# Cross-attention loop: evacuation of the transposed context tokens divided between the Scalar and Vector engines

A Trainium2 kernel in raw Bass, reviewed for correctness before it was run.

## The reference

~~~python
import numpy as np
import jax
import jax.numpy as jnp
def _softmax(x, axis=-1):
    return jax.nn.softmax(x, axis=axis)
def _gelu(x):
    return jax.nn.gelu(x, approximate=True)
def _silu(x):
    return jax.nn.silu(x)
def _sigmoid(x):
    return jax.nn.sigmoid(x)
def _layernorm(x, axis=-1, eps=1e-05):
    m = jnp.mean(x, axis=axis, keepdims=True)
    v = jnp.var(x, axis=axis, keepdims=True)
    return (x - m) / jnp.sqrt(v + eps)
def _scatter_add(tgt, idx, src, axis=0):
    return tgt.at[idx].add(src)
def _segment_sum(src, seg, n):
    return jax.ops.segment_sum(src, seg, n)
kernel_name = 'mk_perceiver_d1_seqx_r4_cb2d18'
def setup_inputs(seed: int=0):
    np.random.seed(seed)
    _w = jnp.asarray
    def _rec_inputs():
        import jax
        import jax.numpy as jnp
        _rk = jax.random.key(seed)
        x = -1.394e-06 + 0.9999 * jax.random.normal(jax.random.fold_in(_rk, 1), (32, 64, 256), jnp.float32)
        _lenS = 64 - jax.random.randint(jax.random.fold_in(_rk, 7), (32,), 0, max(1, 64 // 4) + 1, jnp.int32)
        _lenS2 = 1601 - jax.random.randint(jax.random.fold_in(_rk, 8), (32,), 0, max(1, 1601 // 4) + 1, jnp.int32)
        _ctx_1024P = jax.random.normal(jax.random.fold_in(_rk, 11), (32, 16, 256), jnp.float32)
        _ctx_1024c = jax.random.dirichlet(jax.random.fold_in(_rk, 511), 0.3 * jnp.ones((16,), jnp.float32), (32, 1601))
        _ctx_1024t = jnp.einsum('bsk,bkd->bsd', _ctx_1024c, _ctx_1024P)
        _ctx_1024t = _ctx_1024t * jax.lax.rsqrt(jnp.mean(jnp.square(_ctx_1024t)) + 1e-12) * 0.953939
        ctx_1024 = -0.000392918 + 0.999932 * (_ctx_1024t + 0.3 * jax.random.normal(jax.random.fold_in(_rk, 611), (32, 1601, 256), jnp.float32))
        _validS = jnp.arange(64)[None, :] < _lenS[:, None]
        _validS2 = jnp.arange(1601)[None, :] < _lenS2[:, None]
        _causal = jnp.tril(jnp.ones((64, 64), dtype=bool))
        mask_BxS2_bk0 = jnp.logical_not(jnp.broadcast_to(_validS2[:, :], (32, 1601)))
        return (x, ctx_1024, mask_BxS2_bk0)
    x, ctx_1024, mask_BxS2_bk0 = _rec_inputs()
    def _L0_xattn_setup():
        import jax, jax.numpy as jnp
        import numpy as np
        DIM = 256
        DIM_LATENT = 256
        DIM_HEAD = 64
        INNER = max(DIM, DIM_LATENT)
        HEADS = INNER // DIM_HEAD
        SCALE = DIM_HEAD ** (-0.5)
        LN_EPS = 1e-05
        RMS_EPS = 1e-08
        def layernorm(x, g, b):
            mu = jnp.mean(x, axis=-1, keepdims=True)
            var = jnp.mean(jnp.square(x - mu), axis=-1, keepdims=True)
            return (x - mu) * jax.lax.rsqrt(var + LN_EPS) * g + b
        def rmsnorm(x, gamma):
            n = jnp.linalg.norm(x, axis=-1, keepdims=True) * x.shape[-1] ** (-0.5)
            return x / jnp.maximum(n, RMS_EPS) * gamma
        key = jax.random.key(seed)
        ks = jax.random.split(key, 8)
        b, n, nl = (8, 512, 128)
        x = jax.random.normal(ks[0], (b, n, DIM), dtype=jnp.float32)
        latents = jax.random.normal(ks[1], (b, nl, DIM_LATENT), dtype=jnp.float32)
        mask = jax.random.randint(ks[2], (b, n), 0, 2).astype(bool)
        init = lambda k, shape, fan_in: jax.random.normal(k, shape, jnp.float32) * fan_in ** (-0.5)
        return {'x': x, 'latents': latents, 'mask': mask, 'ln_x_g': jnp.ones((DIM,), jnp.float32), 'ln_x_b': jnp.zeros((DIM,), jnp.float32), 'ln_l_g': jnp.ones((DIM_LATENT,), jnp.float32), 'ln_l_b': jnp.zeros((DIM_LATENT,), jnp.float32), 'q_gamma': jnp.ones((DIM_HEAD,), jnp.float32), 'k_gamma': jnp.ones((DIM_HEAD,), jnp.float32), 'W_q': init(ks[3], (DIM_LATENT, INNER), DIM_LATENT), 'W_kv': init(ks[4], (DIM, 2 * INNER), DIM), 'W_out': init(ks[5], (INNER, DIM_LATENT), INNER), 'b_out': jnp.zeros((DIM_LATENT,), jnp.float32)}
    _L0_xattn_all = _L0_xattn_setup()
    _L0_xattn_in = {k: v for k, v in _L0_xattn_all.items() if k in ('ln_x_g', 'ln_x_b', 'ln_l_g', 'ln_l_b', 'q_gamma', 'k_gamma', 'W_q', 'W_kv', 'W_out', 'b_out')}
    del _L0_xattn_all
    def _L0_attn_setup():
        import jax, jax.numpy as jnp
        import numpy as np
        import math
        NUM_BUCKETS = 32
        MAX_DISTANCE = 128
        N_HEAD = 16
        HEAD_DIM = 64
        HIDDEN = 256
        def _rel_buckets(S):
            half = NUM_BUCKETS // 2
            max_exact = half // 2
            coeff = (half - max_exact) / math.log(MAX_DISTANCE / max_exact)
            pos = jnp.arange(S, dtype=jnp.int32)
            rel = pos[None, :] - pos[:, None]
            arel = jnp.abs(rel)
            base = jnp.where(rel > 0, half, 0)
            distant = max_exact + (jnp.log(jnp.maximum(arel, 1).astype(jnp.float32) / max_exact) * coeff).astype(jnp.int32)
            distant = jnp.minimum(distant, half - 1)
            return base + jnp.where(arel < max_exact, arel, distant)
        key = jax.random.key(seed)
        k1, k2, k3, k4 = jax.random.split(key, 4)
        B, S = (2, 512)
        std = 1.0 / math.sqrt(HIDDEN)
        x = jax.random.normal(k1, (B, S, HIDDEN), dtype=jnp.float32)
        emb_weight = jax.random.normal(k2, (NUM_BUCKETS, N_HEAD), dtype=jnp.float32) * 0.5
        qkv_w = jax.random.normal(k3, (3 * N_HEAD * HEAD_DIM, HIDDEN), dtype=jnp.float32) * std
        o_w = jax.random.normal(k4, (HIDDEN, N_HEAD * HEAD_DIM), dtype=jnp.float32) * std
        return {'x': x, 'emb_weight': emb_weight, 'qkv_w': qkv_w, 'o_w': o_w}
    _L0_attn_all = _L0_attn_setup()
    _L0_attn_in = {k: v for k, v in _L0_attn_all.items() if k in ('emb_weight', 'qkv_w', 'o_w')}
    del _L0_attn_all
    def _L0_ffn_setup():
        import jax, jax.numpy as jnp
        import numpy as np
        D_IN, D_HID = (256, 1024)
        def _ternary(key, shape):
            return jax.random.randint(key, shape, -1, 2).astype(jnp.float32)
        def _tlin(x, w, s):
            return jnp.einsum('bsi,oi->bso', x, w) * s
        key = jax.random.key(seed)
        ks = jax.random.split(key, 12)
        inv = lambda fan: 1.0 / np.sqrt(fan).astype(np.float32)
        return {'x': jax.random.normal(ks[0], (4, 512, D_IN), dtype=jnp.float32), 'w1_w': _ternary(ks[1], (D_HID, D_IN)), 'w1_s': jax.random.uniform(ks[2], (D_HID,), dtype=jnp.float32) * inv(D_IN), 'w2_w': _ternary(ks[3], (D_HID, D_IN)), 'w2_s': jax.random.uniform(ks[4], (D_HID,), dtype=jnp.float32) * inv(D_IN), 'h1_w': _ternary(ks[5], (D_HID, D_HID)), 'h1_s': jax.random.uniform(ks[6], (D_HID,), dtype=jnp.float32) * inv(D_HID), 'h2_w': _ternary(ks[7], (D_HID, D_HID)), 'h2_s': jax.random.uniform(ks[8], (D_HID,), dtype=jnp.float32) * inv(D_HID), 'w3_w': _ternary(ks[9], (D_IN, D_HID)), 'w3_s': jax.random.uniform(ks[10], (D_IN,), dtype=jnp.float32) * inv(D_HID)}
    _L0_ffn_all = _L0_ffn_setup()
    _L0_ffn_in = {k: v for k, v in _L0_ffn_all.items() if k in ('w1_w', 'w1_s', 'w2_w', 'w2_s', 'h1_w', 'h1_s', 'h2_w', 'h2_s', 'w3_w', 'w3_s')}
    del _L0_ffn_all
    return {'x': x, 'ctx_1024': ctx_1024, 'mask_BxS2_bk0': mask_BxS2_bk0, 'L0_xattn_ln_x_g': _L0_xattn_in['ln_x_g'], 'L0_xattn_ln_x_b': _L0_xattn_in['ln_x_b'], 'L0_xattn_ln_l_g': _L0_xattn_in['ln_l_g'], 'L0_xattn_ln_l_b': _L0_xattn_in['ln_l_b'], 'L0_xattn_q_gamma': _L0_xattn_in['q_gamma'], 'L0_xattn_k_gamma': _L0_xattn_in['k_gamma'], 'L0_xattn_W_q': _L0_xattn_in['W_q'], 'L0_xattn_W_kv': _L0_xattn_in['W_kv'], 'L0_xattn_W_out': _L0_xattn_in['W_out'], 'L0_xattn_b_out': _L0_xattn_in['b_out'], 'L0_attn_emb_weight': _L0_attn_in['emb_weight'], 'L0_attn_qkv_w': _L0_attn_in['qkv_w'], 'L0_attn_o_w': _L0_attn_in['o_w'], 'L0_ffn_w1_w': _L0_ffn_in['w1_w'], 'L0_ffn_w1_s': _L0_ffn_in['w1_s'], 'L0_ffn_w2_w': _L0_ffn_in['w2_w'], 'L0_ffn_w2_s': _L0_ffn_in['w2_s'], 'L0_ffn_h1_w': _L0_ffn_in['h1_w'], 'L0_ffn_h1_s': _L0_ffn_in['h1_s'], 'L0_ffn_h2_w': _L0_ffn_in['h2_w'], 'L0_ffn_h2_s': _L0_ffn_in['h2_s'], 'L0_ffn_w3_w': _L0_ffn_in['w3_w'], 'L0_ffn_w3_s': _L0_ffn_in['w3_s']}
def reference(x, ctx_1024, mask_BxS2_bk0, L0_xattn_ln_x_g, L0_xattn_ln_x_b, L0_xattn_ln_l_g, L0_xattn_ln_l_b, L0_xattn_q_gamma, L0_xattn_k_gamma, L0_xattn_W_q, L0_xattn_W_kv, L0_xattn_W_out, L0_xattn_b_out, L0_attn_emb_weight, L0_attn_qkv_w, L0_attn_o_w, L0_ffn_w1_w, L0_ffn_w1_s, L0_ffn_w2_w, L0_ffn_w2_s, L0_ffn_h1_w, L0_ffn_h1_s, L0_ffn_h2_w, L0_ffn_h2_s, L0_ffn_w3_w, L0_ffn_w3_s):
    import jax
    import jax.numpy as jnp
    def _L0_xattn_ref(x, latents, mask, ln_x_g, ln_x_b, ln_l_g, ln_l_b, q_gamma, k_gamma, W_q, W_kv, W_out, b_out):
        import jax, jax.numpy as jnp
        import numpy as np
        DIM = 256
        DIM_LATENT = 256
        DIM_HEAD = 64
        INNER = max(DIM, DIM_LATENT)
        HEADS = INNER // DIM_HEAD
        SCALE = DIM_HEAD ** (-0.5)
        LN_EPS = 1e-05
        RMS_EPS = 1e-08
        def layernorm(x, g, b):
            mu = jnp.mean(x, axis=-1, keepdims=True)
            var = jnp.mean(jnp.square(x - mu), axis=-1, keepdims=True)
            return (x - mu) * jax.lax.rsqrt(var + LN_EPS) * g + b
        def rmsnorm(x, gamma):
            n = jnp.linalg.norm(x, axis=-1, keepdims=True) * x.shape[-1] ** (-0.5)
            return x / jnp.maximum(n, RMS_EPS) * gamma
        b, n, _ = x.shape
        nl = latents.shape[1]
        xn = layernorm(x, ln_x_g, ln_x_b)
        ln = layernorm(latents, ln_l_g, ln_l_b)
        q = ln @ W_q
        kv = jnp.concatenate([xn @ W_kv, ln @ W_kv], axis=1)
        k, v = (kv[..., :INNER], kv[..., INNER:])
        to_heads = lambda t: t.reshape(t.shape[0], t.shape[1], HEADS, DIM_HEAD).transpose(0, 2, 1, 3)
        q, k, v = (to_heads(q), to_heads(k), to_heads(v))
        qn = rmsnorm(q, q_gamma) * SCALE
        kn = rmsnorm(k, k_gamma)
        sim = jnp.einsum('bhid,bhjd->bhij', qn, kn)
        full_mask = jnp.pad(mask, ((0, 0), (0, nl)), constant_values=True)
        neg = -jnp.finfo(sim.dtype).max
        sim = jnp.where(full_mask[:, None, None, :], sim, neg)
        attn = jax.nn.softmax(sim.astype(jnp.float32), axis=-1).astype(sim.dtype)
        out = jnp.einsum('bhij,bhjd->bhid', attn, v)
        out = out.transpose(0, 2, 1, 3).reshape(b, nl, INNER)
        return out @ W_out + b_out
    def _L0_attn_ref(x, emb_weight, qkv_w, o_w):
        import jax, jax.numpy as jnp
        import numpy as np
        import math
        NUM_BUCKETS = 32
        MAX_DISTANCE = 128
        N_HEAD = 16
        HEAD_DIM = 64
        HIDDEN = 256
        def _rel_buckets(S):
            half = NUM_BUCKETS // 2
            max_exact = half // 2
            coeff = (half - max_exact) / math.log(MAX_DISTANCE / max_exact)
            pos = jnp.arange(S, dtype=jnp.int32)
            rel = pos[None, :] - pos[:, None]
            arel = jnp.abs(rel)
            base = jnp.where(rel > 0, half, 0)
            distant = max_exact + (jnp.log(jnp.maximum(arel, 1).astype(jnp.float32) / max_exact) * coeff).astype(jnp.int32)
            distant = jnp.minimum(distant, half - 1)
            return base + jnp.where(arel < max_exact, arel, distant)
        B, S, D = x.shape
        qkv = x @ qkv_w.T
        qkv = qkv.reshape(B, S, 3, N_HEAD, HEAD_DIM)
        q = qkv[:, :, 0].transpose(0, 2, 1, 3)
        k = qkv[:, :, 1].transpose(0, 2, 1, 3)
        v = qkv[:, :, 2].transpose(0, 2, 1, 3)
        bias = emb_weight[_rel_buckets(S)]
        bias = bias.transpose(2, 0, 1)[None]
        scale = HEAD_DIM ** (-0.5)
        scores = jnp.einsum('bhqd,bhkd->bhqk', q, k) * scale + bias
        attn = jax.nn.softmax(scores, axis=-1)
        a = jnp.einsum('bhqk,bhkd->bhqd', attn, v)
        a = a.transpose(0, 2, 1, 3).reshape(B, S, N_HEAD * HEAD_DIM)
        return a @ o_w.T
    def _L0_ffn_ref(x, w1_w, w1_s, w2_w, w2_s, h1_w, h1_s, h2_w, h2_s, w3_w, w3_s):
        import jax, jax.numpy as jnp
        import numpy as np
        D_IN, D_HID = (256, 1024)
        def _ternary(key, shape):
            return jax.random.randint(key, shape, -1, 2).astype(jnp.float32)
        def _tlin(x, w, s):
            return jnp.einsum('bsi,oi->bso', x, w) * s
        h = jax.nn.silu(_tlin(x, w1_w, w1_s)) * _tlin(x, w2_w, w2_s)
        h = jax.nn.gelu(_tlin(h, h1_w, h1_s), approximate=False)
        h = jax.nn.gelu(_tlin(h, h2_w, h2_s), approximate=False)
        return _tlin(h, w3_w, w3_s)
    x = x + _L0_xattn_ref(ctx_1024, _layernorm(x, axis=-1), mask_BxS2_bk0, L0_xattn_ln_x_g, L0_xattn_ln_x_b, L0_xattn_ln_l_g, L0_xattn_ln_l_b, L0_xattn_q_gamma, L0_xattn_k_gamma, L0_xattn_W_q, L0_xattn_W_kv, L0_xattn_W_out, L0_xattn_b_out)
    x = x + _L0_attn_ref(_layernorm(x, axis=-1), L0_attn_emb_weight, L0_attn_qkv_w, L0_attn_o_w)
    x = x + _L0_ffn_ref(_layernorm(x, axis=-1), L0_ffn_w1_w, L0_ffn_w1_s, L0_ffn_w2_w, L0_ffn_w2_s, L0_ffn_h1_w, L0_ffn_h1_s, L0_ffn_h2_w, L0_ffn_h2_s, L0_ffn_w3_w, L0_ffn_w3_s)
    return x
_drawn_inputs = setup_inputs
def setup_inputs(seed=0):
    import zlib
    import numpy as np
    out = dict(_drawn_inputs(seed))
    spreads = {'L0_xattn_ln_x_g': (1.0, 0.2),
     'L0_xattn_ln_x_b': (0.0, 0.1),
     'L0_xattn_ln_l_g': (1.0, 0.2),
     'L0_xattn_ln_l_b': (0.0, 0.1),
     'L0_xattn_q_gamma': (1.0, 0.2),
     'L0_xattn_k_gamma': (1.0, 0.2),
     'L0_xattn_b_out': (0.0, 0.1)}
    factors = {}
    for name, (base, spread) in spreads.items():
        noise = np.random.default_rng([zlib.crc32(name.encode()), seed]).standard_normal(out[name].shape)
        drawn = base * np.exp(spread * noise) if base else spread * noise
        out[name] = jnp.asarray(drawn.astype(out[name].dtype))
    for name, factor in factors.items():
        out[name] = (out[name] * factor).astype(out[name].dtype)
    return out
~~~

## The kernel before

This version passed the check below.

Parts that the change does not touch are left out, as marked.

~~~python
from collections import namedtuple
from contextlib import ExitStack
import numpy as np
import concourse.bass as bass
from concourse import mybir
F32 = mybir.dt.float32
BF16 = mybir.dt.bfloat16
I32 = mybir.dt.int32
U8 = mybir.dt.uint8
ALU = mybir.AluOpType
ACT = mybir.ActivationFunctionType
AX = mybir.AxisListType
ds = bass.ds
P = 128
B, S, D = 32, 64, 256
SC = 1601
FC = D // P
ROWS = B * S
RT = ROWS // P
XH, DH = 4, 64
HP = XH // 2
KT = -(-SC // P)
FRONT = KT * P - SC
NT = B * KT
EC = 4
ER = NT // EC
G = 4
GT = G * P
LW = NT + 4 * G
BB = 5
assert B <= 1 << BB and NT % G == 0 and G * BB < 24
AH = 16
AP_ = AH // 2
HID = 1024
HC = HID // P
BLK = 512
NB = ROWS // BLK
BR = BLK // P
NBUCK = 32
ATW = FC * 3 * AH * DH + AP_ * D
ATP = ATW // RT
FFW = 2 * FC * HID + 2 * HC * HID + HC * D
PIECE = FFW // RT
LN_EPS = 1e-5
RMS_FLOOR = 1e-8 ** 2
MASKED = -1e30
SCALE = DH ** -0.5
QK_BANKS = (0, 1, 6, 7)
PASSES = ((0, 0), (0, 1), (1, 0))
def flat(ap):
    return ap.rearrange("p a b -> p (a b)")
def build(nc, t, out):
    ctx = ExitStack()
    with ctx:
        def sb(name, shape, dt):
            return ctx.enter_context(nc.sbuf_tensor(name, shape, dt))
# ... lines 57 to 93 left out
        ps = [ctx.enter_context(nc.psum_tensor(f"ps{i}", [P, 512], F32)) for i in range(8)]
# ... lines 95 to 149 left out
        xcl = [carve(tmp, 3072 + 512 * i, 512, BF16).rearrange("p (i n) -> p i n", i=G) for i in range(2)]
        xct = carve(tmp, 4096, 1024, BF16).rearrange("p (l c n) -> p l c n", l=2, c=FC)
        ksq = carve(tmp, 5120, 1024).rearrange("p (c n) -> p c n", c=HP)
        kct = carve(tmp, 6144, 1024, BF16).rearrange("p (l c n) -> p l c n", l=2, c=HP)
# ... lines 154 to 198 left out
        q_scr = nc.dram_tensor("q_scr", [B, P, 4 * P], BF16, kind="Internal").ap()
        p_scr = nc.dram_tensor("p_scr", [RT, P, 2 * D], BF16, kind="Internal").ap()
        v_scr = nc.dram_tensor("v_scr", [RT, P, 2 * D], BF16, kind="Internal").ap()
        splits = [(st_qkv, wqkv), (wkg[:, :, 0:D], wkx), (wkg[:, :, D:2 * D], wvx), (st_wo, wo)]
        D_RUN = range(1, RT - 3, 2)
        RUN, LAST = range(6, RT - 2, 2), RT + 5
        AHEAD = RT
# ... lines 206 to 209 left out
        names = """x_in work_in small_in wstage_in const_set gains
# ... lines 211 to 214 left out
                a_qst a_pst a_vst
                acc_zero b_ld0 b_ld1 b_qld b_st b_ve b_rs b_n b_hi b_lo b_lo2 b_t b_tl b_eh b_el b_k b_ksq b_khi b_klo
                b_ss b_ms b_rr b_s b_sn b_p b_ph b_pl b_pv b_acc
                c_ld0 c_ld1 c_zero c_sel c_sums c_csum c_uh c_ul c_ub c_ot c_step c_on c_oh c_ol c_t c_te c_o c_x
# ... lines 219 to 222 left out
        q = namedtuple("Semaphores", names)(*(ctx.enter_context(nc.semaphore(name)) for name in names))
# ... lines 224 to 427 left out
                                     ALU.subtract).then_inc(q.f_lo, 1)
            for k in range(-3, D_RUN.start):
                d_step(k)
            with po.Fori(D_RUN.start, D_RUN.stop) as k:
                d_step(k)
            for k in range(D_RUN.stop, RT + 1):
                d_step(k)
            def e_block(n, ahead):
                for m in range(HC):
                    po.wait_ge(q.e_hi, HC * n + (m + 1))
                    po.tensor_tensor(hb[0][:, 1, m], hf[m % 2], hb[0][:, 0, m], ALU.subtract).then_inc(q.e_lo, 1)
                if ahead:
                    block_deviations(n + 5, n * BR + BR)
                    for i in range(BR):
                        po.wait_ge(q.r_hi, n * BR + (2 * RT + BR + i + 1))
                        po.tensor_tensor(d_rl, d_rn[:, :], d_rh, ALU.subtract).then_inc(q.r_lo, 1)
            with po.Fori(0, NB - 1) as n:
                e_block(n, True)
            e_block(NB - 1, False)
        @block.scalar
        def _(act):
            act.wait_ge(q.wstage_in, 16 * 2)
            for k, (full, parts) in enumerate(splits):
                if k == 1:
                    act.wait_ge(q.wkg, FC)
                act.activation(parts[:, 0], full, ACT.Copy).then_inc(q.split_hi, 1)
            act.wait_ge(q.small_in, 16 * 8)
            act.activation(bo[:, 0, :], bof[:, :], ACT.Copy).then_inc(q.bo_hi, 1)
            def a_step(k, p):
                loop = not isinstance(k, int)
                if runs(k, 5):
                    act.wait_ge(q.a_s, k - 4)
                    if loop or k > 6:
                        act.wait_ge(q.a_plo, k - 6)
                    act.activation(pl_a[1 - p], ps[5][:, 0:D], ACT.Exp).then_inc(q.a_p, 1)
                if runs(k, 4):
                    act.wait_ge(q.a_t, k - 3)
                    if loop or k > 5:
                        act.wait_ge(q.a_s, k - 5)
                    act.activation(klt[p], ps[6][:, :].rearrange("p (k n) -> p k n", k=4), ACT.Copy).then_inc(q.a_kt, 1)
                if runs(k, 0):
                    act.wait_ge(q.r_t, k + 1)
                    if loop or k > 1:
                        act.wait_ge(q.a_qkv, k - 1)
                    act.activation(aT[p].rearrange("p l c n -> p (l c n)"), ps[7][:, :].bitcast(BF16)[:, 0:4 * P],
                                   ACT.Copy).then_inc(q.r_e, 1)
                if runs(k, 0):
                    act.wait_ge(w_ld[p], 8 * k + (16 - 8 * p))
                    act.activation(wat[:, 0, ds(k * ATP, ATP)], st_at[p], ACT.Copy).then_inc(q.w_hi, 1)
                if runs(k, 5):
                    act.wait_ge(q.a_p, k - 4)
                    if loop or k > 6:
                        act.wait_ge(q.a_pst, 16 * k - 96)
                    act.activation(pls[1 - p][:, 0], pl_a[1 - p], ACT.Copy).then_inc(q.a_phi, 1)
                if runs(k, -2):
                    act.wait_ge(q.r_n, k + 3)
                    if loop or k >= 0:
                        act.wait_ge(q.r_t, k + 1)
                    act.activation(a_rh[:, p], a_rn[:, p], ACT.Copy).then_inc(q.r_hi, 1)
                if runs(k, 2):
                    act.wait_ge(q.a_gq, k - 1)
                    if loop or k > 3:
                        act.wait_ge(q.a_t, k - 3)
                    act.activation(qkhi[p], qkraw[p], ACT.Copy).then_inc(q.a_hi, 1)
                if runs(k, 1):
                    act.wait_ge(q.a_qkv, k)
                    if loop or k > 2:
                        act.wait_ge(q.a_ss, k - 2)
                    act.activation(sq2[1 - p], ps[2 * (1 - p)][:, :], ACT.Square).then_inc(q.a_sq, 1)
                    if loop or k > 2:
                        act.wait_ge(q.a_vst, 16 * k - 32)
                    act.activation(vst[1 - p][:, 0], ps[2 * (1 - p) + 1][:, 0:D], ACT.Copy).then_inc(q.a_vhi, 1)
            for k in range(-2, RUN.start):
                a_step(k, k % 2)
            with act.Fori(RUN.start, RUN.stop - 1, 2) as k:
                for p in range(2):
                    a_step(k + p, p)
            def b_high(w1, h, k, used):
                half = slice(k * G // 2, (k + 1) * G // 2)
                act.wait_ge(q.b_n, w1 - (1 - k) * G // 2)
                if used:
                    act.wait_ge(q.b_pv, w1 - 2 * G - (1 - k) * G // 2)
                act.activation(flat(xch[h][:, half]), flat(xt[h][:, half]), ACT.Copy).then_inc(q.b_hi, G // 2)
            for k in range(RUN.stop, LAST):
                a_step(k, k % 2)
                if k == AHEAD + 1:
                    b_high(G, 0, 0, False)
                    b_high(G, 0, 1, False)
                if k == AHEAD + 2:
                    b_high(2 * G, 1, 0, False)
            act.wait_ge(q.pos_sb, 3)
            act.wait_ge(q.list_sb, 4 + G)
            act.wait_ge(q.consts_bf, 1)
            act.wait_ge(q.bk_sb, 2)
            count = act.value_load(wn[0:1, 0:1], min_val=1, max_val=NT)
            def b_keys(w1):
                for c in range(HP):
                    act.wait_ge(q.b_k, w1 - (HP - 1 - c) * G // HP)
                    act.activation(ksq[:, c], ps[2 + c][:, :], ACT.Square,
                                   bias=bk[:, c:c + 1]).then_inc(q.b_ksq, G // HP)
                for c in range(HP):
                    act.activation(kct[:, 0, c], ps[2 + c][:, :], ACT.Identity,
                                   bias=bk[:, c:c + 1]).then_inc(q.b_khi, G // HP)
            def b_exp(w, columns):
                act.wait_ge(q.b_sn, w + G)
                act.wait_ge(q.b_pv, w)
                for k in range(2):
                    half = slice(k * G // 2, (k + 1) * G // 2)
                    for i in range(half.start, half.stop):
                        act.activation(pr[:, i], pr[:, i], ACT.Exp, bias=maskb[:, ds(columns[i], 1)]).then_inc(q.b_p, 1)
                    act.wait_ge(q.b_p, w + half.stop)
                    act.activation(flat(prh[:, half]), flat(pr[:, half]), ACT.Copy).then_inc(q.b_ph, G // 2)
            b_keys(G)
            with act.Fori(0, count, 2 * G) as w:
                for h in range(2):
                    at = w + h * G
                    columns = [act.value_load(wl[0:1, 1, ds(at + i, 1)], min_val=0, max_val=NT) for i in range(G)]
                    b_high(at + 2 * G, 1 - h, 1, True)
                    b_exp(at, columns)
                    act.wait_ge(q.b_ss, at + G)
                    act.wait_ge(q.b_s, at + G)
                    b_keys(at + 2 * G)
                    b_high(at + 3 * G, h, 0, True)
            b_high(count + 2 * G, 1, 1, True)
            act.wait_ge(q.b_acc, count)
            act.wait_ge(q.b_lo, count + 2 * G)
            act.wait_ge(q.b_lo2, count + 2 * G)
            act.wait_ge(q.b_t, count + G)
            def c_high(n, j, first=False):
                if not first:
                    act.wait_ge(q.c_ot, n - 1)
                for c in range(FC):
                    last = act.activation(c_uh[j][:, c], acc_heads(n, c), ACT.Copy)
                last.then_inc(q.c_uh, 1)
            def c_out_high(n, j):
                act.wait_ge(q.c_on, n + 1)
                act.activation(c_oth[j], c_ot[j], ACT.Copy).then_inc(q.c_oh, 1)
            def c_transposed(n, j):
                act.wait_ge(q.c_t, n + 1)
                act.activation(c_otT[j].rearrange("p l c n -> p (l c n)"), ps[2 + j][:, :].bitcast(BF16)[:, 0:4 * P],
                               ACT.Copy).then_inc(q.c_te, 1)
            c_high(0, 0, first=True)
            c_high(1, 1, first=True)
            c_out_high(0, 0)
            with act.Fori(1, RT - 2, 2) as n:
                for j in range(2):
                    c_high(n + (j + 1), j)
                    c_transposed(n + (j - 1), j)
                    c_out_high(n + j, 1 - j)
            c_transposed(RT - 2, 0)
            c_out_high(RT - 1, 1)
            c_transposed(RT - 1, 1)
            def row_store(n, bank, at):
                act.wait_ge(q.r_t, at)
                act.activation(rowT[:, :, :, ds(n * P, P)],
                               ps[bank][:, :].bitcast(BF16)[:, 0:4 * P].rearrange("p (l c n) -> p l c n", l=2, c=FC),
                               ACT.Copy).then_inc(q.r_e, 1)
            def d_qk(n, c):
                act.wait_ge(q.d_qk, 4 * n + (c + 1))
                act.activation(qkh[:, 4 * c:4 * c + 4].rearrange("p c n -> p (c n)"), ps[QK_BANKS[c]][:, :], ACT.Copy,
                               scale=SCALE if c < 2 else 1.0).then_inc(q.d_qhi, 1)
            def d_step(k, p):
                if runs(k, 0):
                    for l, done in enumerate((q.d_peh, q.d_pel)):
                        act.wait_ge(q.d_pt, 2 * k + (l + 1))
                        act.activation(pT[:, l].rearrange("p c n -> p (c n)"), ps[4 + l][:, :].bitcast(BF16),
                                       ACT.Copy).then_inc(done, 1)
                if norms(k):
                    act.wait_ge(q.r_n, k + (RT + 4))
                    act.wait_ge(q.r_t, k + (RT + 3))
                    act.activation(d_rh, d_rn[:, :], ACT.Copy).then_inc(q.r_hi, 1)
                if runs(k, 0):
                    act.wait_ge(q.f_ld, 16 * k + 16)
                    act.activation(wff[:, 0, ds(k * PIECE, PIECE)], wst, ACT.Copy).then_inc(q.f_hi, 1)
                if runs(k, -1):
                    for c in range(2):
                        act.wait_ge(q.d_v, 2 * k + (c + 3))
                        act.activation(vh[1 - p][:, c * 512:c * 512 + 512], ps[c][:, :], ACT.Copy).then_inc(q.d_vhi, 1)
                    act.wait_ge(q.d_sub, k + 2)
                    act.activation(flat(sc), flat(sc), ACT.Exp).then_inc(q.d_ex, 1)
                if runs(k, 0):
                    act.wait_ge(q.d_pv, k + 1)
                    for b in range(2):
                        act.activation(ath[:, :, b * S:b * S + S], ps[6 + b][:, :].rearrange("p (c n) -> p c n", c=AP_),
                                       ACT.Copy).then_inc(q.d_ahi, 1)
                if runs(k, -2):
                    d_qk(k + 2, 0)
                    d_qk(k + 2, 1)
                if runs(k, -1):
                    act.wait_ge(q.d_pn, k + 2)
                    act.activation(flat(sph), flat(sc), ACT.Copy).then_inc(q.d_phi, 1)
                if runs(k, -2):
                    d_qk(k + 2, 2)
                    d_qk(k + 2, 3)
                if norms(k):
                    row_store((k + 3) % RT if isinstance(k, int) else k + 3, 0, k + (RT + 4))
            for k in range(-3, D_RUN.start):
                d_step(k, k % 2)
            with act.Fori(D_RUN.start, D_RUN.stop - 1, 2) as k:
                for i in range(2):
                    d_step(k + i, 1 - i)
            for k in range(D_RUN.stop, RT + 1):
                d_step(k, k % 2)
            def e_block(n, ahead):
                for m in range(HC):
                    act.wait_ge(q.e_1, HC * n + (m + 1))
                    if m < 2:
                        act.wait_ge(q.e_hf, HC * n)
                    else:
                        act.wait_ge(q.e_hf, HC * n + (m - 1))
                    act.activation(sil[m % 2], ps[2 * (m % 2)][:, :], ACT.Silu,
                                   scale=hs[:, 0, m:m + 1]).then_inc(q.e_sil, 1)
                for layer, (ready, done) in enumerate(((q.e_h1, q.e_g1), (q.e_h2, q.e_g2))):
                    for m in range(HC):
                        tile = layer * HC + m - 1
                        if ahead and 0 < tile <= BR:
                            row_store(n * BR + (BR + tile - 1), (tile - 1) % 2, n * BR + (2 * RT + BR + tile))
                        if ahead and 0 <= tile < BR:
                            act.wait_ge(q.r_n, n * BR + (2 * RT + BR + tile + 1))
                            act.activation(d_rh, d_rn[:, :], ACT.Copy).then_inc(q.r_hi, 1)
                        act.wait_ge(ready, HC * n + (m + 1))
                        act.activation(hb[1 - layer][:, 0, m], ps[4 + m % 2][:, :], ACT.Gelu,
# ... lines 650 to 654 left out
                        act.activation(hf[m % 2], ps[4 + m % 2][:, :], ACT.Gelu,
                                       scale=hs[:, 2 + layer, m:m + 1]).then_inc(done, 1)
            with act.Fori(0, NB - 1) as n:
                e_block(n, True)
            e_block(NB - 1, False)
        @block.vector
        def _(v):
            rows_moments, group_moments = (q.m_halves, q.m_terms), (q.n_halves, q.n_terms)
            def moments(st, to, var, sems, k, done, step=1):
                halves, terms = sems
                n = st.shape[1]
# ... lines 666 to 673 left out
                v.wait_ge(terms, 3 * k)
                v.tensor_tensor(var, dev, spread, ALU.add).then_inc(done, step)
            v.wait_ge(q.work_in, 16 * 8)
            v.tensor_copy(maskbf, mask8).then_inc(q.maskbf, 1)
# ... lines 678 to 722 left out
            v.wait_ge(q.r_rs, 1)
            with v.Fori(0, RT - 3, 4) as n:
                for j in range(4):
                    v.tensor_scalar(flat(xn1[:, ds(n + j, 1), :]), flat(xres[:, ds(n + j, 1), :]), mv[:, ds(n + j, 1), 0],
                                    rstd[:, ds(n + j, 1)], ALU.subtract, ALU.mult).then_inc(q.x1_n, 1)
                v.wait_ge(q.x1_n, n + 4)
                for j in range(4):
                    v.bn_stats(flat(stats[:, ds(n + j, 1), :]), flat(xn1[:, ds(n + j, 1), :])).then_inc(q.r_st, 1)
            v.wait_ge(q.r_st, 2 * RT)
            moments(stats, mv, var_eps[:, :], rows_moments, 2, q.r_ve)
            for k, (full, parts) in enumerate(splits):
                v.wait_ge(q.split_hi, k + 1)
                v.tensor_tensor(parts[:, 1], full, parts[:, 0], ALU.subtract).then_inc(q.split_lo, 1)
            v.wait_ge(q.bo_hi, 1)
            v.tensor_tensor(bo[:, 1, :], bof[:, :], bo[:, 0, :], ALU.subtract).then_inc(q.bo_lo, 1)
            v.wait_ge(q.bk_ps, 1)
            v.tensor_copy(bk[:, :], ps[6][:, 0:HP]).then_inc(q.bk_sb, 1)
            v.tensor_copy(bv[:, :], ps[7][:, 0:D]).then_inc(q.bk_sb, 1)
            v.wait_ge(q.bias_ps, 1)
            for k in range(2):
                for h in range(2):
                    r = slice(h * S, h * S + S)
                    v.tensor_copy(bias[r, :, k * 32:k * 32 + 32],
                                  ps[k][r, :].rearrange("p (j c h) -> p c h j", c=AP_, h=2)[:, :, h, :]
                                  ).then_inc(q.bias_sb, 1)
            def a_step(k, p):
                loop = not isinstance(k, int)
                if runs(k, 4):
                    v.wait_ge(q.a_t, k - 3)
                    if loop or k > 5:
                        v.wait_ge(q.a_qst, 16 * k - 80)
                        v.wait_ge(q.a_s, k - 5)
                    for h in range(2):
                        r = slice(h * S, h * S + S)
                        v.tensor_copy(qpair[p][r, :, :, h * S:h * S + S],
                                      ps[4][r, :].rearrange("p (k b n) -> p b k n", k=4, b=2)).then_inc(q.a_qp, 1)
                if runs(k, -2):
                    n = k + 2
                    if loop or k >= 0:
                        v.wait_ge(q.r_lo, k + 1)
                    v.scalar_tensor_tensor(a_rn[:, p], flat(xn1[:, ds(n, 1), :]), mv[:, ds(n, 1), 0], lng,
                                           ALU.subtract, ALU.mult).then_inc(q.r_g, 1)
                    v.wait_ge(q.r_g, k + 3)
                    v.scalar_tensor_tensor(a_rn[:, p], a_rn[:, p], rstd[:, ds(n, 1)], lnb,
                                           ALU.mult, ALU.add).then_inc(q.r_n, 1)
                if runs(k, 2):
                    row = qkraw[p].rearrange("p (h d) -> p h d", d=DH)
                    v.wait_ge(q.a_rr, k - 1)
                    v.tensor_tensor(row, row, rr[:, ds(k * 8 - 16, 8)].rearrange("p (h o) -> p h o", o=1)
                                    .broadcast_to([P, 8, DH]), ALU.mult).then_inc(q.a_qkn, 1)
                if runs(k, 0):
                    v.wait_ge(q.w_hi, k + 1)
                    v.tensor_tensor(wat[:, 1, ds(k * ATP, ATP)], st_at[p], wat[:, 0, ds(k * ATP, ATP)],
                                    ALU.subtract).then_inc(q.w_lo, 1)
                if runs(k, 1):
                    j = 1 - p
                    v.wait_ge(q.a_sq, k)
                    if loop or k > 2:
                        v.wait_ge(q.a_lo, k - 2)
                    v.tensor_copy(qkraw[j], ps[2 * j][:, :]).then_inc(q.a_raw, 1)
                    v.tensor_reduce(ss[:, ds(k * 8 - 8, 8)], sq2[j].rearrange("p (h d) -> p h d", d=DH),
                                    AX.X, ALU.add).then_inc(q.a_ss, 1)
                    v.wait_ge(q.a_vhi, k)
                    v.tensor_tensor(vst[j][:, 1], ps[2 * j + 1][:, 0:D], vst[j][:, 0], ALU.subtract).then_inc(q.a_vlo, 1)
                    v.wait_ge(q.a_ss, k)
                    v.tensor_scalar(ss[:, ds(k * 8 - 8, 8)], ss[:, ds(k * 8 - 8, 8)], 1.0 / DH, RMS_FLOOR,
                                    ALU.mult, ALU.max).then_inc(q.a_ms, 1)
            v.wait_ge(q.r_rs, 2)
            for k in range(-2, RUN.start):
                a_step(k, k % 2)
            with v.Fori(RUN.start, RUN.stop - 1, 2) as k:
                for p in range(2):
                    a_step(k + p, p)
            def b_stats(w1, h):
                v.wait_ge(b_ld[h], 8 * w1 + (1 - h) * 8 * G)
                for i in range(G):
                    v.bn_stats(cst[:, i], xt[h][:, i]).then_inc(q.b_st, 1)
            def b_moments(w1):
                v.wait_ge(q.b_st, w1)
                moments(cst, cmv, cve, group_moments, w1, q.b_ve, G)
            def b_norm(w1, h, k):
                v.wait_ge(q.b_rs, w1)
                for i in range(k * G // 2, (k + 1) * G // 2):
                    v.tensor_scalar(xt[h][:, i], xt[h][:, i], cmv[:, i, 0:1], crs[:, i:i + 1],
                                    ALU.subtract, ALU.mult).then_inc(q.b_n, 1)
            for k in range(RUN.stop, LAST):
                a_step(k, k % 2)
                if k in (AHEAD + 1, AHEAD + 2):
                    for half in range(2):
                        b_norm((k - AHEAD) * G, k - AHEAD - 1, half)
                if k in (AHEAD, AHEAD + 1):
                    b_stats((k - AHEAD + 1) * G, k - AHEAD)
                    b_moments((k - AHEAD + 1) * G)
            count = v.value_load(wn[0:1, 0:1], min_val=1, max_val=NT)
            def b_tokens(w1):
                for l, (transposed, done) in enumerate(((q.b_t, q.b_eh), (q.b_tl, q.b_el))):
                    v.wait_ge(transposed, w1)
                    v.tensor_copy(xct[:, l].rearrange("p c n -> p (c n)"), ps[l][:, :].bitcast(BF16)).then_inc(done, G)
            def b_keys(w1, c):
                v.wait_ge(q.b_khi, w1 - G // HP * (HP - 1 - c))
                v.scalar_tensor_tensor(kct[:, 1, c], ps[2 + c][:, :], bk[:, c:c + 1], kct[:, 0, c],
                                       ALU.add, ALU.subtract).then_inc(q.b_klo, G // HP)
            def b_mean_squares(w1):
                v.wait_ge(q.b_ss, w1)
                v.tensor_scalar(sm1[:, :], ps[6][:, 0:AH], 1.0 / DH, RMS_FLOOR, ALU.mult, ALU.max).then_inc(q.b_ms, G)
            def b_scores(w1):
                v.wait_ge(q.b_rr, w1)
                for k in range(2):
                    v.wait_ge(q.b_s, w1 - (1 - k) * G // 2)
                    v.tensor_tensor(pr[:, 2 * k:2 * k + 2].rearrange("p i (h n) -> p (i h) n", n=S),
                                    ps[5 + k][:, :].rearrange("p (k n) -> p k n", n=S),
                                    sm2[:, 8 * k:8 * k + 8].rearrange("p (k o) -> p k o", o=1).broadcast_to([P, 8, S]),
                                    ALU.mult).then_inc(q.b_sn, G // 2)
            def b_low_second(w1, h):
                half = slice(G // 2, G)
                v.wait_ge(q.b_hi, w1)
                v.tensor_tensor(flat(xcl[h][:, half]), flat(xt[h][:, half]), flat(xch[h][:, half]),
                                ALU.subtract).then_inc(q.b_lo2, G)
            def b_low(w, k):
                half = slice(k * G // 2, (k + 1) * G // 2)
                v.wait_ge(q.b_ph, w + half.stop)
                v.tensor_tensor(flat(prl[:, half]), flat(pr[:, half]), flat(prh[:, half]),
                                ALU.subtract).then_inc(q.b_pl, G // 2)
            def b_sum(w, i, batch):
                v.wait_ge(q.b_pv, w + (i + 1))
                v.wait_ge(q.b_acc, w + i)
                sums, ones = acc[:, ds(batch, 1), :], accs[:, ds(batch, 1), :]
                v.tensor_tensor(flat(sums), flat(sums), ps[0 if i % 2 == 0 else 7][:, :], ALU.add)
                v.tensor_tensor(flat(ones), flat(ones), ps[1 if i % 2 == 0 else 4][:, 0:HP], ALU.add).then_inc(q.b_acc, 1)
            v.wait_ge(q.acc_zero, 2)
            b_low_second(G, 0)
            b_tokens(G)
            for c in range(HP):
                b_keys(G, c)
            b_mean_squares(G)
            b_low_second(2 * G, 1)
            with v.Fori(0, count, 2 * G) as w:
                for h in range(2):
                    at = w + h * G
                    b_scores(at + G)
                    packed = v.value_load(wl[0:1, 3, ds(at, 1)], min_val=0, max_val=(1 << BB * G) - 1)
                    batches = [v.snap((packed >> BB * i) & (B - 1)) for i in range(G)]
                    b_tokens(at + 2 * G)
                    b_stats(at + 3 * G, h)
                    b_low(at, 0)
                    b_moments(at + 3 * G)
                    b_low(at, 1)
                    b_norm(at + 3 * G, h, 0)
                    b_sum(at, 0, batches[0])
                    b_norm(at + 3 * G, h, 1)
                    b_mean_squares(at + 2 * G)
                    b_sum(at, 1, batches[1])
                    for c in range(HP):
                        b_keys(at + 2 * G, c)
                    for i in range(2, G - 1):
                        b_sum(at, i, batches[i])
                    b_low_second(at + 3 * G, h)
                    b_sum(at, G - 1, batches[G - 1])
            v.wait_ge(q.b_acc, count)
            for j in range(2):
                for b in range(2):
                    v.memset(c_pb[j][b * S:b * S + S, :, :, 1 - b, :].rearrange("p l h n -> p (l h) n"), 0.0
                             ).then_inc(q.c_zero, 1)
            v.wait_ge(q.c_sums, 1)
            v.tensor_copy(csum.rearrange("p t (k h) -> p h t k", h=2),
                          ps[6][:, 0:RT * XH].rearrange("p (h t k) -> p h t k", h=2, t=RT)).then_inc(q.c_csum, 1)
            def row_stats(n):
                v.bn_stats(flat(stats[:, ds(n, 1), :]), flat(xres[:, ds(n, 1), :])).then_inc(q.r_st, 1)
            def c_normalise(n, j):
                v.wait_ge(q.c_ot, n + 1)
                v.tensor_tensor(sm1[:, 0:XH], ps[j][:, D:D + XH], flat(csum[:, ds(n, 1), :]), ALU.add).then_inc(q.c_step, 1)
                v.wait_ge(q.c_ub, n + 1)
                v.tensor_tensor(c_ot[j], ps[j][:, 0:D], c_ub[j], ALU.add).then_inc(q.c_step, 1)
                v.wait_ge(q.c_step, 3 * n + 2)
                v.reciprocal(sm2[:, 0:XH], sm1[:, 0:XH]).then_inc(q.c_step, 1)
                v.wait_ge(q.c_step, 3 * n + 3)
                heads_ = c_ot[j].rearrange("p (h d) -> p h d", h=XH)
                v.tensor_tensor(heads_, heads_, sm2[:, 0:XH].rearrange("p (h o) -> p h o", o=1)
                                .broadcast_to([P, XH, DH]), ALU.mult).then_inc(q.c_on, 1)
            def c_low(n, j):
                v.wait_ge(q.c_oh, n + 1)
                v.tensor_tensor(c_otl[j], c_ot[j], c_oth[j], ALU.subtract).then_inc(q.c_ol, 1)
            def c_residual(n, j):
                v.wait_ge(q.c_o, n + 1)
                v.tensor_tensor(flat(xres[:, ds(n, 1), :]), flat(xres[:, ds(n, 1), :]), ps[4 + j][:, 0:D],
                                ALU.add).then_inc(q.c_x, 1)
                v.wait_ge(q.c_x, n + 1)
                row_stats(n)
            for j in range(2):
                c_normalise(j, j)
                c_low(j, j)
            with v.Fori(2, RT - 1, 2) as n:
                for j in range(2):
# ... lines 916 to 1009 left out
            def e_block(n, ahead):
# ... lines 1011 to 1021 left out
                if ahead:
                    block_moments(n + 5, n * BR + BR)
                for layer, ready in enumerate((q.e_g1, q.e_g2)):
                    for m in range(HC):
                        v.wait_ge(ready, HC * n + (m + 1))
# ... lines 1027 to 1043 left out
        def _(pe):
# ... lines 1045 to 1091 left out
            def a_step(k, p):
                loop = not isinstance(k, int)
                if runs(k, 0):
                    pe.wait_ge(q.r_lo, k + 1)
                    if loop or k > 0:
                        pe.wait_ge(q.r_e, k)
                    for l, part in enumerate((a_rh, a_rl)):
                        for c in range(FC):
                            at = (l * FC + c) * P
# ... lines 1101 to 1114 left out
                if runs(k, 3):
# ... lines 1116 to 1120 left out
                    for kind in range(2):
                        for l, part in enumerate((qkhi[j], qklo[j])):
                            for h in range(HP):
                                last = pe.matmul(ps[4 + 2 * kind][:, (2 * l + h) * P:(2 * l + h + 1) * P],
# ... lines 1125 to 1150 left out
            def b_transpose(w1, h):
                pe.wait_ge(q.b_lo, w1)
                pe.wait_ge(q.b_lo2, w1)
                for l, (part, done) in enumerate(((xch[h], q.b_t), (xcl[h], q.b_tl))):
                    for c in range(FC):
                        for i in range(G):
                            at = c * GT + i * P
                            last = pe.transpose(ps[l][:, :].bitcast(BF16)[:, at:at + P], part[:, i, c * P:(c + 1) * P],
                                                ident[:, :])
                    last.then_inc(done, G)
            def b_keys(w1):
                pe.wait_ge(q.b_eh, w1)
                for h in range(HP):
                    for k, (l, c) in enumerate(((0, 0), (0, 1), (1, 0), (1, 1))):
                        pe.matmul(ps[2 + h][:, :], wkx[:, l, c, h * P:(h + 1) * P], xct[:, 0, c, :],
                                  start=k == 0, stop=False)
                pe.wait_ge(q.b_el, w1)
                for h in range(HP):
                    for c in range(FC):
                        last = pe.matmul(ps[2 + h][:, :], wkx[:, 0, c, h * P:(h + 1) * P], xct[:, 1, c, :],
                                         start=False, stop=c == FC - 1)
                    last.then_inc(q.b_k, G // HP)
# ... lines 1173 to 1245 left out
            def c_transpose(n, j):
                pe.wait_ge(q.c_ol, n + 1)
                for l, part in enumerate((c_oth[j], c_otl[j])):
                    for c in range(HP):
                        at = (l * HP + c) * P
# ... lines 1251 to 1277 left out
            def rows_transpose(bank, parts):
                for l, part in enumerate(parts):
                    for c in range(FC):
                        at = (l * FC + c) * P
# ... lines 1282 to 1308 left out
            def d_step(k, p):
                loop = not isinstance(k, int)
                if runs(k, 0):
                    pe.wait_ge(q.d_phi, k + 1)
                    pe.wait_ge(q.d_plo, k + 1)
                    for l, part in enumerate((sph, spl)):
                        if l == 1 and (loop or k > 0):
                            pe.wait_ge(q.d_x, k)
# ... lines 1317 to 1374 left out
            def feed_forward(passes):
                swapped = [(r, l) for l, r in passes]
                def e_block(n, ahead):
                    pe.wait_ge(q.r_e, n * BR + (2 * RT + BR))
                    for m in range(HC):
                        if m >= 2:
                            pe.wait_ge(q.e_hf, HC * n + (m - 1))
                        for k, w in enumerate((w1, w2)):
                            last = product(ps[2 * (m % 2) + k][:, :],
                                           [(lambda l, c=c: w[:, l, c, m * P:(m + 1) * P],
                                             lambda r, c=c: rowT[:, r, c, ds(n * BLK, BLK)]) for c in range(FC)],
                                           passes=passes)
                        last.then_inc(q.e_1, 1)
                    for layer, (w, ready, done) in enumerate(((h1, q.e_g1, q.e_h1), (h2, q.e_g2, q.e_h2))):
                        for m in range(HC):
                            if m < 2:
# ... lines 1391 to 1394 left out
                            for c in range(HC):
# ... lines 1396 to 1400 left out
                                for l, r in passes:
                                    last = pe.matmul(ps[4 + m % 2][:, :], w[:, l, c, m * P:(m + 1) * P],
                                                     hb[layer][:, r, c], start=k == 0, stop=k == len(passes) * HC - 1)
                                    k += 1
                            last.then_inc(done, 1)
                            tile = layer * HC + m - 1
                            if ahead and 0 <= tile < BR:
# ... lines 1408 to 1433 left out
def kernel(**inputs):
# ... lines 1435 to 1476 left out
    t = {k: nc.dram_tensor("in_" + k, v.shape, mybir.dt.from_np(v.dtype), kind="ExternalInput").ap()
         for k, v in arrays.items()}
    out = nc.dram_tensor("out", [ROWS, D], F32, kind="ExternalOutput").ap()
# ... lines 1480 to 1483 left out
~~~

## The change

Each group of four context tiles is transposed into PSUM as a high bf16 part in `ps[0]` and a low part in `ps[1]`, and both banks must reach `xct` before the key projection can finish. The change takes the high bank off the Vector engine and gives it to the Scalar engine, so the two copies run side by side and the busy Vector queue loses one full-bank copy per group. The Scalar copy sits between the two halves of the exponentials, where the next group's transposes should already be done. The existing semaphores `b_t`, `b_eh`, `b_tl` and `b_el` keep their counts, and only the producer of `b_eh` moves.

~~~diff
--- before.py
+++ after.py
@@ -519,8 +519,12 @@
             act.wait_ge(q.list_sb, 4 + G)
             act.wait_ge(q.consts_bf, 1)
             act.wait_ge(q.bk_sb, 2)
             count = act.value_load(wn[0:1, 0:1], min_val=1, max_val=NT)
+            def b_tokens(w1):
+                act.wait_ge(q.b_t, w1)
+                act.activation(xct[:, 0].rearrange("p c n -> p (c n)"), ps[0][:, :].bitcast(BF16),
+                               ACT.Copy).then_inc(q.b_eh, G)
             def b_keys(w1):
                 for c in range(HP):
                     act.wait_ge(q.b_k, w1 - (HP - 1 - c) * G // HP)
                     act.activation(ksq[:, c], ps[2 + c][:, :], ACT.Square,
@@ -534,10 +538,13 @@
                 for k in range(2):
                     half = slice(k * G // 2, (k + 1) * G // 2)
                     for i in range(half.start, half.stop):
                         act.activation(pr[:, i], pr[:, i], ACT.Exp, bias=maskb[:, ds(columns[i], 1)]).then_inc(q.b_p, 1)
+                    if k == 0:
+                        b_tokens(w + 2 * G)
                     act.wait_ge(q.b_p, w + half.stop)
                     act.activation(flat(prh[:, half]), flat(pr[:, half]), ACT.Copy).then_inc(q.b_ph, G // 2)
+            b_tokens(G)
             b_keys(G)
             with act.Fori(0, count, 2 * G) as w:
                 for h in range(2):
                     at = w + h * G
@@ -814,11 +821,10 @@
                     b_stats((k - AHEAD + 1) * G, k - AHEAD)
                     b_moments((k - AHEAD + 1) * G)
             count = v.value_load(wn[0:1, 0:1], min_val=1, max_val=NT)
             def b_tokens(w1):
-                for l, (transposed, done) in enumerate(((q.b_t, q.b_eh), (q.b_tl, q.b_el))):
-                    v.wait_ge(transposed, w1)
-                    v.tensor_copy(xct[:, l].rearrange("p c n -> p (c n)"), ps[l][:, :].bitcast(BF16)).then_inc(done, G)
+                v.wait_ge(q.b_tl, w1)
+                v.tensor_copy(xct[:, 1].rearrange("p c n -> p (c n)"), ps[1][:, :].bitcast(BF16)).then_inc(q.b_el, G)
             def b_keys(w1, c):
                 v.wait_ge(q.b_khi, w1 - G // HP * (HP - 1 - c))
                 v.scalar_tensor_tensor(kct[:, 1, c], ps[2 + c][:, :], bk[:, c:c + 1], kct[:, 0, c],
                                        ALU.add, ALU.subtract).then_inc(q.b_klo, G // HP)
~~~

## The check

The check is the build for the chip, then a run in the instruction-level simulator with its race detector on. The run must end, and the outputs must be finite and agree with the reference within bounds. The ways it can end:

A. it passes
B. a data race: two accesses to the same memory (SBUF, PSUM or DRAM) that nothing orders, a PSUM bank conflict among them
C. a semaphore race: a wait that different increments can meet, or an increment or clear that is not ordered with a wait and can change what the wait sees
D. deadlock or hang: instructions wait on each other for ever, whether the build finds the cycle, the simulator stops, or the run times out
E. NaN or inf turns up in an output or on the way
F. wrong values: finite, but they differ from the reference by more than the check allows
G. a read of memory that was never written or still holds another tile's data, or an access out of bounds
H. the build refuses the kernel: no space, an operand or instruction that the hardware rules do not allow, or a check of the builder such as low-precision accumulation
I. the chip stops the program with an error

## The review, before the run

**Counts.** The Scalar `b_tokens(G)` runs once before the loop. `b_tokens(w + 2 * G)` then runs once per `b_exp`, guarded by `if k == 0`. Each call adds G to `b_eh`, as the Vector copy did. With G = 4 the waits on `b_t` are 4, 8, 12 and so on up to `count + G`. The unchanged line `act.wait_ge(q.b_t, count + G)` after the loop confirms that the PE supplies that total. `b_el` keeps its count. In the shown code `b_eh` has one incrementer, and its next increment needs a later `b_t`, which the PE issues after passing the earlier `b_eh` wait.

**Deadlock, the main risk.** Scalar now blocks on `b_t >= at + 2G` before it produces any `b_ph` for group `at`.
- The transposes need `b_lo` and `b_lo2` at `at + 2G`. Both rest on `b_hi` counts of at most `at + 2G`, which `b_high(at + 2 * G, 1 - h, 1, True)` completes before `b_exp` starts.
- That `b_high` waits for `b_pv >= at`, so the previous group's PV already precedes these transposes on the PE. The `b_pv >= w` wait in `b_exp` adds nothing new.
- `b_exp` first needs `b_sn >= at + G`. In the old Vector order `b_scores(at + G)` also preceded `b_tokens(at + 2 * G)`, so `b_eh` already depended on those scores.
- The old Vector queue waited for `b_t` before `b_low(at, 0)`, so the transposes cannot depend on `b_pl`. A PE wait on `b_ph` alone ahead of them would close a cycle. However, PV writes `ps[0]`, and its `b_sum` came after the old token copy, so PV cannot precede the transposes.
- Prologue: `b_t(G)` needs the `b_high(G, 0, …)` calls made at `AHEAD + 1` and `b_low_second(G, 0)`. Neither waits on later Scalar work.

**`ps[0]`.** The PE writes it and Scalar reads it after `act.wait_ge(q.b_t, w1)`. It is reused by PV and read by `b_sum` for even i.
- The PE's `b_keys` waits on both `b_eh` and `b_el`, so the order in which the two copies finish does not matter.
- If the hidden PV relied on `b_pl` instead, it would still be ordered. `b_pl` follows `b_ph`, and the token copy precedes the first `prh` copy on Scalar.
- The next transposes wait for `b_lo2`. Its producer `b_low_second` follows `b_sum` 0 to 2 on Vector, so the last read of `ps[0]` is done. `b_sum(G - 1)` uses banks 7 and 4.
- The concurrent Vector read is of `ps[1]`. The Trainium skill's page "PSUM — Partial Sum Buffer" makes collisions a matter of one bank and quadrant, so two banks are safe.

**`xct[:, 0]`.**
- Writing it again must follow the key matmuls of the previous group. Those precede the transposes in the PE stream, and `b_t` is raised by the last high transpose.
- The first write into this part of `tmp` inherits everything Vector knew. `acc_zero` and `b_low_second(G, 0)` reach Scalar through `b_lo2`, the PE and `b_t`.
- After the loop, Vector's `memset` of `c_pb` and users gated by `b_acc >= count` could touch the same carve. Vector's `b_keys` waited on `b_khi >= count + G`, which Scalar raises after its last token copy. A chain of waits gives the order.

**Shapes and dtypes.** The source is 1024 bf16 of a 2 KiB bank and the destination is 2 × 512 bf16. The `pT` evacuation already uses this whole-bank bf16 Scalar read. The transposes fill all 1024 columns. The output is SBUF, so the PSUM narrow-write rule does not apply.

**Numerics.** A bf16 to bf16 `ACT.Copy` loses nothing.

**Registers.** One more wait of the form `w + constant` appears beside identical ones.

**Least trust.** The hidden PE loop body and the post-loop reuse of `tmp` matter most, since a consumer that took `b_el` to imply the high copy would now race. Nothing shown does so, and a reuse that waits for the key matmuls also inherits `b_eh`.

Chances: A 0.91, B 0.03, C 0.01, D 0.03, E 0.003, F 0.007, G 0.004, H 0.005, I 0.001.
Forecast: A

## The result

The version passed the check.

## Which parts matter

Each of these was run through the same check:

- the change without its part at lines 538 to 540 (from `act.wait_ge(q.b_p, w + half.stop)`) of the kernel before: deadlocked ("DeadlockException: Deadlock detected! / simulate(): machine quiescent with 40 timeline(s) still parked — deadlock: /   core 0 I-1031: parked on SemWait { wait: SyncWait { sync_type: semaphore, id: 182, ant_name: Some("b_ms"), wait_mode: sem_ge_imm, wait_value: Some(4), wait_reg: None }, receive_overhead_ns: 8 }")
- the change without its part at lines 818 to 820 (from `for l, (transposed, done) in enumerate(((q.b_t, q.b_eh), (q.b_tl, q.b_`) of the kernel before: failed with a data race ("PsumBankConflict: PSUM bank conflict (core 0): DVE READ(ps0) and the earlier Activation READ(ps0) both use PSUM bank 0, partitions 0-31, and nothing orders them: the earlier instruction is Activation instruction #153 and engine DVE is only synchronized with Activation instructions through #152. Two engines may not access one 2048-byte PSUM bank within the same 32-partition quadrant at the same time, reads included and whether or not their bytes overlap (here partitions 0-127 on Activation and 0-127 on DVE): the bank is one single-ported RAM per partition")

## Why

The change moves the producer of `b_eh` from Vector to Scalar, and the move has two halves that need each other. The runs with a part left out decide both.

**Scalar must produce `b_eh`.** The part at lines 538 to 540 adds both calls, `b_tokens(G)` before the loop and `b_tokens(w + 2 * G)` inside `b_exp`. Without it nothing in the printed code raises `b_eh`, because Vector's copy now raises only `b_el`.
- On the PE, `b_keys` stops at `pe.wait_ge(q.b_eh, w1)`, ahead of the matmuls that raise `b_k`.
- On Scalar, `b_keys(G)` waits for that `b_k` before it raises `b_khi`.
- On Vector, `b_keys(G, c)` waits for `b_khi`, and `b_mean_squares(G)`, which raises `b_ms`, stands after it.

The reported wait on `b_ms` for 4, which is G, fits the end of this chain. The line that waits there is not printed. The printed chain shows a missing producer, not a cycle.

**Vector must stop reading `ps[0]`.** With Vector's old loop kept, both engines copy bank 0 after the same `b_t` wait. The run failed with "DVE READ(ps0) and the earlier Activation READ(ps0) both use PSUM bank 0", although both are reads. In the real change Vector's copy reads `ps[1]`, a different bank. The kept loop would also give `b_eh` 2G per group, but the report names only the bank conflict.

**`ps[0]` between Scalar's copy and Vector's `b_sum`.** Both directions are ordered by printed lines.
- Copy, then sum: Scalar runs `b_tokens(w + 2 * G)` before the first `prh` copy raises `b_ph`. Vector's `b_low(at, 0)` waits on `b_ph`, and it stands before `b_sum(at, 0, batches[0])`.
- Sum, then next copy: `b_sum` reads bank 0 for i = 0 and 2. `b_low_second(at + 3 * G, h)` follows them and raises `b_lo2`. The PE's `b_transpose` waits on `b_lo2` and raises `b_t`, and Scalar's copy waits on `b_t`.

Moving the call out of `b_exp`, behind both `prh` copies, would remove the first of these orders. The order would then have to come from `b_eh` and the PE's own sequence (not run).

**Counts.** The copies serve groups 4, 8, 12 and so on, one prologue call and one per `b_exp`, and each adds G. The PE's `b_keys(w1)` waits for `b_eh` at `w1`; its calls are not printed. A target of `w + G` in place of `w + 2 * G` would be met early, by the previous group's transposes (not run).

**No new cycle.** In `b_exp(at)` Scalar waits for `b_t` at `at + 2G` before it raises any `b_ph` for `at`. The transposes need `b_lo` and `b_lo2` at `at + 2G`. The printed `b_hi` producers for that group, the two `b_high` calls, come earlier in Scalar's order. The old Vector queue already waited for this `b_t` before `b_low(at, 0)`, so the transposes could not depend on `b_pl`. A PE wait on `b_ph` alone ahead of the transposes would have closed a cycle; the run ended, so there was none on the path simulated.

**Not settled.** The PE loop body and the carve of `c_pb` are left out, so the order of PV's write to `ps[0]` behind Scalar's copy and the reuse of `tmp` after the loop rest on the pass. No run shows whether the change is faster.

## On a chip

The pass leaves the speed on a chip open, since no timing is shown. Bank safety there rests on the code's semaphore order and on the Trainium skill's page "PSUM — Partial Sum Buffer", which lets ScalarE read PSUM in any dtype at element-aligned addresses and confines collisions to one bank and quadrant. No chip run is shown.

## The review in hindsight

The forecast of A was right. The deciding step was to trace the new wait through Scalar's own order: the `b_high` call that completes `b_hi` for the group at `at + 2G` precedes `b_exp`, and the old Vector queue already held `b_low` behind the same `b_t`. That narrowed the deadlock question; a PE wait on `b_ph` alone ahead of the transposes, which the review named, stayed open until the run.

The review also had both directions of the `ps[0]` reuse, through `b_ph` with `b_pl` one way and `b_low_second` with `b_lo2` the other. It could have stated the first more directly: `b_low` itself puts Vector behind Scalar's copy, so the later `b_sum` read needs no assumption about what PV waits for, though PV's own write to `ps[0]` still does.

Its count of one incrementer for `b_eh` and its remark that two banks are safe are the two points the left-out runs bear on. One leaves `b_eh` with no producer and deadlocks; the other puts both engines on bank 0 and is refused as a bank conflict. The places it trusted least, the hidden PE body and the reuse of `tmp`, did not fail.

## What to carry to other kernels

When work moves from one engine to another, check both halves: the new engine must raise the semaphore on every trip, prologue included, and the old engine must drop the access that moved, while any other access it keeps that conflicts with the new engine's needs an order with it. A leftover read counts, because two engines that read one PSUM bank and quadrant with nothing ordering them can collide. Then rebuild each order that used to come free from the old engine's queue as a chain of waits, in both directions. When a deadlock report names a semaphore far down the chain, walk back to the one that lost its producer.
